# A change to a kernel

A Trainium2 kernel in raw Bass. Each change is traced through the code before it is run; then its result is given, and at the end why.

## The inputs

The reference program's inputs, by name, type and shape:

~~~text
x: float32 [4, 512, 288]
cond_1152: float32 [4, 288]
L0_cond_P: float32 [288, 64]
L0_cond_W: float32 [2016, 288]
L0_cond_b: float32 [2016]
L1_cond_W_qkv: float32 [288, 864]
L1_cond_b_qkv: float32 [864]
L1_cond_W_proj: float32 [288, 288]
L1_cond_b_proj: float32 [288]
L1_cond_W_fc1: float32 [288, 1152]
L1_cond_b_fc1: float32 [1152]
L1_cond_W_fc2: float32 [1152, 288]
L1_cond_b_fc2: float32 [288]
L1_cond_W_ada: float32 [288, 1728]
L1_cond_b_ada: float32 [1728]
L2_cond_w_qkv: float32 [288, 864]
L2_cond_b_qkv: float32 [864]
L2_cond_w_proj: float32 [288, 288]
L2_cond_b_proj: float32 [288]
L2_cond_qn_g: float32 [18]
L2_cond_qn_b: float32 [18]
L2_cond_kn_g: float32 [18]
L2_cond_kn_b: float32 [18]
L2_cond_w1: float32 [288, 1152]
L2_cond_b1: float32 [1152]
L2_cond_w2: float32 [1152, 288]
L2_cond_b2: float32 [288]
L2_cond_w_ada: float32 [288, 1728]
L2_cond_b_ada: float32 [1728]
L3_cond_w_adaln: float32 [288, 1728]
L3_cond_b_adaln: float32 [1728]
L3_cond_w_qkv: float32 [288, 864]
L3_cond_b_qkv: float32 [864]
L3_cond_w_proj: float32 [288, 288]
L3_cond_b_proj: float32 [288]
L3_cond_w_gate: float32 [288, 4]
L3_cond_w1: float32 [4, 288, 1152]
L3_cond_b1: float32 [4, 1152]
L3_cond_w2: float32 [4, 1152, 288]
L3_cond_b2: float32 [4, 288]
~~~

## The kernel

This version passes the check below. Parts that the changes do not touch are left out, as marked.

~~~python
from contextlib import ExitStack
import math
import numpy as np
import concourse.bass as bass
from concourse import mybir
F32 = mybir.dt.float32
F32R = mybir.dt.float32r
U32 = mybir.dt.uint32
ALU = mybir.AluOpType
ACT = mybir.ActivationFunctionType
AX = mybir.AxisListType.X
B, N, C = 4, 512, 288
# ... lines 13 to 15 left out
LAYERS = 3
# ... lines 17 to 20 left out
QROWS = (126, 126, 126, 126, 72)
# ... lines 22 to 33 left out
LAST, SEL = LAYERS - 1, B - 1
# ... lines 35 to 76 left out
def attention_window(l, b):
# ... lines 78 to 88 left out
    if y < B:
        if l != 1:
            out += [(t, "place", l, y, g) for g, t in enumerate((8, 16, 24, 32))]
            out += [(t, "qk", l, y, j) for j, t in enumerate((2, 4, 12, 20, 22))]
            out += [(t, "v", l, y, k) for k, t in enumerate((1, 9, 17, 25))]
        else:
# ... lines 95 to 98 left out
            out += [(t, "qk", l, y, j) for j, t in enumerate((7, 9, 14, 17, 27))]
            out += [(t, "v", l, y, k) for k, t in enumerate((4, 6, 15, 22))]
    if y2 < B:
        out += [(4 + t, "stats1", l, y2, t) for t in range(TT)]
        out += [(12 if l == 1 else 18, "mean1", l, y2, 0)]
        out += [(t, "ln1", l, y2, c) for c, t in enumerate((23, 25, 26) if l == 1 else (26, 27, 29))]
# ... lines 105 to 114 left out
    if b == B - 1:
# ... lines 116 to 119 left out
        out += [(4 + 4 * q, "split", l, first + q, 0) for q in range(6)]
# ... lines 121 to 130 left out
def dense_window(l, v):
    n = l + 1
    out = [(4, "fin", l, v - 1, 0)] if v > 0 else []
    if v == 0:
        out += leaving(l)
        out += [(8, "load", l, PIECE["wq", n, 0, 2], 0)]
        for c in range(3):
            out += [(4 + 5 * c, "centre", n, c, 0)] if n == 1 else []
            out += [(5 + 5 * c, "split", n, PIECE["wq", n, 0, c], 0)]
        out += [(17, "bias", n, 0, 0)]
    if v == 1:
# ... lines 142 to 145 left out
        out += [(t, "ln1", n, 0, c) for c, t in enumerate((17, 19, 21))]
    if v == 2:
        out += [(0, "vones", n, 0, 0)]
        out += [(t // 2, "stats2", l, 3, t) for t in range(TT)] + [(3, "mean2", l, 3, 0)]
        if n != 1:
            out += [(t, "ln2", l, 3, c) for c, t in enumerate((8, 10, 12))]
            out += [(t, "qk", n, 0, j) for j, t in enumerate((5, 7, 9, 13, 15))]
# ... lines 153 to 155 left out
        else:
# ... lines 157 to 160 left out
            out += [(16, "qk", n, 0, 0), (17, "qk", n, 0, 1)]
            out += [(t, "place", n, 0, g) for g, t in enumerate((20, 25))]
    if v == 3:
        if n != 1:
# ... lines 165 to 168 left out
            out += [(t, "ln1", n, 1, c) for c, t in enumerate((12, 14, 16))]
        else:
            out += [(t, "v", n, 0, t) for t in range(TT)]
            out += [(t, "qk", n, 0, j) for j, t in ((2, 5), (3, 7), (4, 8))]
# ... lines 173 to 175 left out
            out += [(t, "ln1", n, 1, c) for c, t in enumerate((10, 11, 12))]
# ... lines 177 to 186 left out
def grouped_window(l, v):
# ... lines 188 to 191 left out
    if v == 0:
        out += leaving(l)
        for b, gate, turn, power, place, weight, move in ((0, 14, 15, 16, None, 18, None), (1, 17, 19, 21, 22, 23, 30),
                                                          (2, 30, 32, 35, 35, 41, 42), (3, 43, 45, 47, 48, 50, 51)):
            out += [(gate, "gate", l, b, 0), (turn, "gturn", l, b, 0), (power, "gexp", l, b, 0), (weight, "weigh", l, b, 0)]
            if b > 0:
                out += [(place, "rank", l, b, 0), (move, "scatter", l, b, 0)]
        out += [(4, "modrow", l, 1, 0), (12, "mod", l, 1, 0), (18, "modrow", l, 2, 0), (29, "mod", l, 2, 0),
                (31, "modrow", l, 3, 0), (38, "mod", l, 3, 0), (50, "table", l, 0, 0)]
# ... lines 201 to 205 left out
    if v + 1 < WINDOWS[l]:
# ... lines 207 to 209 left out
        out += [(t, "split", l, first + q, 0) for q, t in enumerate((5, 7, 9, 12, 14, 16) if v > 0 else (1, 3, 7, 9, 12, 15))]
        out += [(9 if v > 0 else 16, "side", l, v + 1, 0)]
    if i == -1:
        out += [(4, "xg", l, 0, 0), (14, "ext", l, 0, 0)] + [(11 + 2 * c, "lng", l, 0, c) for c in range(3)]
    if i == 0:
        out += [(6, "init", l, 0, 0)]
    if 0 <= i < GROUPED - 1:
        out += [(1, "xg", l, i + 1, 0), (14, "ext", l, i + 1, 0)] + [(11 + 2 * c, "lng", l, i + 1, c) for c in range(3)]
    if i >= 0:
        out += [(6 + 2 * t, "gsum", l, i, t) for t in range(TT)]
# ... lines 220 to 222 left out
def opening():
# ... lines 224 to 227 left out
    out += [(t, "ln1", 0, 0, c) for c, t in enumerate((5, 6, 7))]
    out += [(t, "qk", 0, 0, j) for j, t in enumerate((8, 9, 13, 14, 18))]
# ... lines 230 to 234 left out
    out += [(t, "ln1", 0, 1, c) for c, t in enumerate((24, 26, 28))]
    return out + [(22, "max", 0, 0, 0)]
def items():
# ... lines 238 to 244 left out
    for t, kind, l, b, k in [x for x in out if x[1] in ("mean1", "mean2")]:
        out += [(t + 3 + (i if TICKS[t][0] == "a" else 0), "scale", l, b, TT * (kind == "mean2") + i) for i in range(TT)]
    return sorted(out, key=lambda x: x[0])
ITEMS = items()
ON_BANK = ("ln1", "ln2", "lng", "qk", "tok", "v", "max", "proj", "gate", "gturn", "rank")
def number(kinds):
    return {tuple(key): n for n, key in enumerate(key for t, *key in ITEMS if key[0] in kinds)}
MISC = number(ON_BANK)
HELD = number(("ln1", "ln2", "lng", "qk"))
HELD_KEYS = list(HELD)
NORM = number(("mean1", "mean2"))
NORM_KEYS = list(NORM)
QKS = number(("qk",))
QK_KEYS = list(QKS)
TOK = number(("tok",))
ROOT = number(("root",))
def row_bank(l, s, i):
    if s >= 2:
        return 3 + (16 * (s - 2) + i) % 3
    if l == 0 and s == 0:
        return (5, 6, 0, 1, 2)[i % 5]
    return 5 + i % 2
def hidden_bank(s):
    return 5 if s == 1 else 4
def piece_window(l, v):
    return v if l == LAST else 0
def row_room(l, s, i):
    k = 16 * s + i
    before = [m for m in range(k) if row_bank(l, m // 16, m % 16) == row_bank(l, s, i)]
    return before[-1] + 1 if before else 0
LAG = {
# ... lines 276 to 287 stand in the diff
    out = [[] for _ in TICKS]
    for t, *key in ITEMS:
        if key[0] not in LAG[engine]:
            continue
        at, parts = t + LAG[engine][key[0]], in_parts(t, key[0], key[1])
        if engine == "PE":
            out[at].append((*key, (0, 1) if not parts else (0,)))
            if parts:
                out[at + 1].append((*key, (1,)))
# ... lines 297 to 302 stand in the diff
    return u % 4 // 2, u % 2, u // 4
def build(nc, a, out):
    with ExitStack() as ctx:
        start = nc.sbuf_base + (-nc.sbuf_base) % 32
        def at(offset, name, shape, dt=F32):
            return nc.alloc_sbuf_tensor_at(name, shape, dt, offset=start + offset)
        ps = ctx.enter_context(nc.psum_tensor("ps", [128, 8, 512], F32))
        sk_rows = nc.dram_tensor("sk_rows", (B, SKP), F32)
        gate_rows = nc.dram_tensor("gate_rows", (LAYERS, B, 2, C), F32).ap()
        heads_t = nc.dram_tensor("heads_t", (B, 2 * H, 2, HD, N), F32).ap()
        mod_rows = nc.dram_tensor("mod_rows", (B, 2, CW), F32).ap()
        tok_rows = nc.dram_tensor("tok_rows", (XROWS, PAY), F32).ap()
        out_rows = out.rearrange("b n c -> (b n) c")
        o_w1, o_w2, o_qk, o_stage, o_wq, o_v, o_hq, o_ot, o_pr, o_raw, o_wp, o_rest = (
            0, 23040, 43776, 76544, 84736, 102016, 112256, 122496, 134784, 151168, 161408, 166016)
        W1 = [at(o_w1, "W1a", [128, 5, FF], F32R), at(o_qk, "W1b", [128, 5, FF], F32R)]
        W2 = [at(o_w2, "W2a", [128, 2, FT, C], F32R), at(o_qk + 23040, "W2b", [128, 2, FT, C], F32R)]
        QK = at(o_qk, "QK", [128, 4, 2, 2, N], F32R)
        stage = at(o_stage, "stage", [126, 2, 2, N], F32R)
# ... lines 322 to 357 left out
        X = rest("X", [128, B * TT, C])
        gsum = X[:, TT:2 * TT, :]
        res = [X[:, TT * (2 + z):TT * (3 + z), :] for z in range(2)]
        ident = rest("ident", [128, 128])
        ada = rest("ada", [128, LAYERS, 3, 4, B])
# ... lines 363 to 366 left out
        shift = rest("shift", [128, TT])
# ... lines 368 to 371 left out
        act32 = rest("act32", [128, 2, N])
# ... lines 373 to 406 left out
        earlier = at(o_qvar, "earlier", [128, 128])
# ... lines 408 to 413 left out
        before = rest("before", [128, 4])
# ... lines 415 to 422 left out
        spots = {"low": [o_qk + 20736, o_wq], "high": [o_v, o_raw], "late": [o_gbc, o_qkcol]}
# ... lines 424 to 442 left out
        BB = early("low", "BB", [128, 2, 2, D])
        Psb = early("low", "Psb", [128, 3, D])
        ccol = early("low", "ccol", [128, 3, B])
        cexp = early("low", "cexp", [128, 3, B])
        csil = early("low", "csil", [128, 3, 32])
        GT = early("low", "GT", [128, 2 * D])
        under = early("low", "under", [128, D + LEAD])
        lagged = early("low", "lagged", [128, D + LEAD])
        unit4 = early("low", "unit4", [128, D])
        below = early("low", "below", [128, D])
        shifted = early("low", "shifted", [128, D])
        unit = early("low", "unit", [128, D])
        unit2 = early("low", "unit2", [128, D])
        mask = early("low", "mask", [128, D])
        pick = early("low", "pick", [128, 16])
        RG = early("low", "RG", [128, 4, D + LEAD])
        G2 = early("low", "G2", [128, 4, 2 * D])
        W = early("low", "W", [128, 2 * D])
        SH = early("low", "SH", [128, D + LEAD])
        roots = early("low", "roots", [128, D + LEAD, 2])
        rootd = early("low", "rootd", [128, D])
        NB = early("low", "NB", [128, D])
        small = early("low", "small", [128, 8])
        halves = early("low", "halves", [128, 2])
        RT = early("low", "RT", [128, D])
        Up = early("low", "Up", [128, 2, D])
        X1 = early("low", "X1", [128, 2, D])
        def half(b):
            return slice(D * (b % 2), D * (b % 2) + D)
        def sem(name):
            return ctx.enter_context(nc.semaphore(name))
# ... lines 474 to 486 left out
        dve_done = sem("dve_done")
# ... lines 488 to 519 left out
        raw_lo = sem("raw_lo")
        bias_set = sem("bias_set")
        sums = sem("sums")
        centred = sem("centred")
        wp_in = sem("wp_in")
        col_in = sem("col_in")
        agate_in = [sem(f"agate_in{z}") for z in range(2)]
        mlp_in = sem("mlp_in")
        b2_in = sem("b2_in")
        wg_hi = sem("wg_hi")
        wg_lo = sem("wg_lo")
        ones_set = sem("ones_set")
        vones_set = sem("vones_set")
        var_ready = sem("var_ready")
        rstd_ready = sem("rstd_ready")
        xn_part = sem("xn_part")
        xn_ready = sem("xn_ready")
# ... lines 537 to 542 stand in the diff
        root_set = sem("root_set")
        inv_set = sem("inv_set")
        qn_ready = sem("qn_ready")
        heads_out = [sem(f"heads_out{j}") for j in range(QT)]
        qk_in = [sem(f"qk_in{g}") for g in range(4)]
        mrow_in = [sem(f"mrow_in{z}") for z in range(2)]
        a_full = sem("a_full")
        a_free = sem("a_free")
        b_full = sem("b_full")
        b_free = sem("b_free")
        av_done = sem("av_done")
        o_out = sem("o_out")
        o_rec = sem("o_rec")
        o_mul = sem("o_mul")
        ot_ready = sem("ot_ready")
        proj_done = sem("proj_done")
        f_full = sem("f_full")
# ... lines 560 to 587 left out
        def step():
            steps[0] += 1
            return steps[0]
# ... lines 591 to 594 left out
        def phase_end(eng):
            eng.sem_inc(phase_over, 1)
        def parts(dst, c):
            if c < 2:
                return dst[:, c, :], dst[:, 2 + c, :], slice(0, 128)
            return dst[0:96, 4, :], dst[32:64, 4, :], slice(32, 64)
        def bc3(ap, n):
            return ap.unsqueeze(1).broadcast_to([ap.shape[0], n, ap.shape[1]])
        def target(kind, l, i):
            return hq(i) if kind == "ln1" else hm(l, i) if kind == "ln2" else tile_x(i)
        def hq_over(l, b):
            ends = [("v", l, b, TT - 1), ("tok", l, b, 2 * TT - 1) if l == 1 else ("qk", l, b, QT - 1)]
            return max(MISC[k] for k in ends) + 1
        def proj_over(l, b):
            return MISC["proj", l, b, TT - 1] + 1
# ... lines 610 to 635 left out
        def _(sp):
# ... lines 637 to 662 left out
            def load_piece(n):
# ... lines 664 to 666 left out
                if n == THREE + 2:
                    sp.wait_ge(misc_full, proj_over(LAST, B - 1))
                if kind == "w1" and l == 1 and c == 0:
                    sp.wait_ge(misc_full, MISC["qk", 1, B - 1, QT - 1] + 1)
# ... lines 671 to 719 left out
            def spill(l, b, j):
                key = ("qk", l, b, j)
                sp.wait_ge(low_done, HELD[key] + 1)
                z, n = QKS[key] % 2, QROWS[j] // HD
                for part in range(2):
                    sp.dma_start(heads_t[b, 7 * j:7 * j + n, part],
                                 stage[0:QROWS[j], z, part, :].bitcast(F32)).then_inc(heads_out[j], 16)
            def place(l, b, g):
# ... lines 728 to 735 left out
                for qk in range(2):
                    for half in range(2):
                        h, r = 8 * g + 4 * qk + 2 * half, HALF * half
                        both, single = (0, QR2) if qk == 0 else (QR1, 0)
                        sp.dma_start(QK[r + both:r + both + 2 * HD, g, qk, :, :].bitcast(F32),
                                     heads_t[b, h:h + 2].rearrange("h p d n -> (p d) h n")).then_inc(qk_in[g], 16)
                        sp.dma_start(QK[r + single:r + single + HD, g, qk, :, :].bitcast(F32),
# ... lines 743 to 751 left out
            def place_max(l, s):
                m = STEPS * l + s
                sp.wait_ge(misc_free, MISC["max", l, s, 0] + 1)
# ... lines 755 to 758 left out
            def load_rows(kind, l, b):
# ... lines 760 to 762 left out
                elif kind == "agate":
# ... lines 764 to 767 left out
                    if n >= 2:
                        sp.wait_ge(misc_free, proj_over(*divmod(n - 2, B)))
# ... lines 770 to 780 left out
                else:
                    sp.wait_ge(misc_full, proj_over(l, B - 1))
                    if l == LAST:
                        sp.wait_ge(misc_free, proj_over(l, B - 1))
                    sp.dma_start(b2_at(l, 0), wide(a[f"b2_{l}"][0:1])).then_inc(b2_in, 16)
            def mod_load(b):
                sp.wait_ge(mod_out, 96)
                if b == 1:
                    sp.wait_ge(misc_full, hq_over(LAST, B - 1))
# ... lines 790 to 793 left out
            def tile_load(l, v):
                sp.wait_ge(xs_out, ALL_XS)
                if v >= 2:
                    sp.wait_ge(misc_full, MISC["lng", l, v - 2, 2] + 1)
# ... lines 798 to 811 left out
            def side_load(l, v):
                sp.wait_ge(misc_free, proj_over(l, B - 1))
# ... lines 814 to 820 left out
            for todo in agenda("SP"):
                for kind, l, i, k in todo:
                    if kind == "qk":
# ... lines 824 to 846 left out
        def _(pool):
# ... lines 848 to 878 left out
            pool.tensor_tensor(mask[:, :], below[:, :], unit[:, :], ALU.subtract).then_inc(consts, 1)
# ... lines 880 to 911 left out
            def low_weights(n):
                hi, lo, rows, low, src = weights(n)
                pool.wait_ge(raw_hi, n + 1)
                high = hi if low.start == 0 else hi[64:low.stop]
                pool.tensor_tensor(lo, src[low], high.bitcast(F32), ALU.subtract).then_inc(raw_lo, 1)
# ... lines 917 to 923 left out
            def norm(key):
# ... lines 925 to 930 left out
                pool.tensor_tensor(shift[:, :], mv[:, :, 0], rstd[:, :], ALU.mult).then_inc(pool_done, 1)
                pool.wait_ge(pool_done, pool_step())
                pool.tensor_scalar(shift[:, :], shift[:, :], -1.0, None, ALU.mult).then_inc(rstd_ready, 1)
                pool.wait_ge(rstd_ready, i + 1)
            def per_head(x):
                return x.unsqueeze(2).broadcast_to([x.shape[0], x.shape[1], HD])
            def work(kind, l, i, k):
                key = (kind, l, i, k)
                if kind == "ones":
                    if l == 0:
                        pool.memset(HQ[BROW:BROW + 2, 4, :].bitcast(F32), 1.0).then_inc(ones_set, 1)
                        pool.wait_ge(ones_set, 1)
                    else:
                        pool.wait_ge(misc_full, proj_over(l - 1, B - 1))
                    pool.memset(HQ0[BROW:BROW + 2, 4, :].bitcast(F32), 1.0).then_inc(ones_set, 1)
                    pool.wait_ge(ones_set, l + 2)
                elif kind == "vones":
                    if l > 0:
                        pool.wait_ge(f_full, FT * (WBASE[l - 1] + 2))
                    pool.memset(V[:, :, :, :], 1.0).then_inc(vones_set, 1)
                    pool.wait_ge(vones_set, l + 1)
# ... lines 952 to 957 stand in the diff
                        z, rows = QKS[key] % 2, slice(0, QROWS[k])
                        hi, lo = stage[rows, z, 0, :], stage[rows, z, 1, :]
                    else:
                        hi, lo, rows = parts(target(kind, l, i), k)
                        hi = hi if k < 2 else hi[32:64]
                    pool.tensor_tensor(lo, act32[rows, h % 2, :], hi.bitcast(F32), ALU.subtract).then_inc(low_done, 1)
                    pool.wait_ge(low_done, h + 1)
                elif kind == "out":
                    n = STEPS * l + i
                    pool.wait_ge(o_rec, n + 1)
                    pool.tensor_tensor(oTok[:, :, :], oTok[:, :, :],
                                       rsum[:, :].unsqueeze(2).broadcast_to([128, 16, 32]), ALU.mult).then_inc(o_mul, 1)
                    pool.wait_ge(o_mul, n + 1)
                elif kind == "proj":
                    p = STEPS * l + 4 * i + k
                    pool.wait_ge(misc_free, MISC[key] + 1)
                    pool.tensor_tensor(X[:, TT * i + k, :], X[:, TT * i + k, :], ptmp[:, p % 2, :], ALU.add).then_inc(proj_done, 1)
                    pool.wait_ge(proj_done, p + 1)
                elif kind == "tok":
                    n = TOK[key]
                    x = QN[:, k % TT, C * (k // TT):C * (k // TT) + C]
                    pool.wait_ge(misc_free, MISC[key] + 1)
# ... lines 980 to 990 left out
                elif kind == "centre":
# ... lines 992 to 996 left out
                    pool.tensor_tensor(x, x, per_head(csum[rows]), ALU.subtract).then_inc(centred, 1)
                    pool.wait_ge(centred, i + 1)
                elif kind == "split":
# ... lines 1000 to 1038 left out
                elif kind == "wg":
# ... lines 1040 to 1042 left out
                    for c in range(2):
                        pool.tensor_tensor(Wg[:, 2 + c, :], rawg[:, c, :], Wg[:, c, :].bitcast(F32), ALU.subtract).then_inc(wg_lo, 1)
                        pool.wait_ge(wg_lo, c + 1)
                    pool.tensor_tensor(Wg[64:96, 4, :], rawg[64:96, 2, :], Wg[64:96, 4, :].bitcast(F32), ALU.subtract).then_inc(wg_lo, 1)
# ... lines 1047 to 1061 left out
        def _(dve):
# ... lines 1063 to 1090 left out
            def column(j):
# ... lines 1092 to 1101 left out
                dve.tensor_scalar(sh, alpha, 0.0, 0.5, ALU.is_ge, ALU.subtract).then_inc(dve_done, 1)
# ... lines 1103 to 1126 left out
            def low_third(n, k):
                hi, lo, rows, low, src = weights(n)
                dve.wait_ge(raw_hi, n + 1)
                high, at = (hi if low.start == 0 else hi[64:low.stop]), slice(C * k, C * k + C)
                ins = dve.tensor_tensor(lo[:, at], src[low][:, at], high[:, at].bitcast(F32), ALU.subtract)
# ... lines 1132 to 1142 left out
            for j in range(D + LEAD):
                column(j)
                for slot, kind, *args in BACKGROUND:
# ... lines 1146 to 1153 left out
                    if kind == "split" and slot == j:
# ... lines 1155 to 1171 left out
            def negmax_unit(l, s, i):
                n = 16 * (STEPS * l + s) + i
                m = STEPS * l + s
                if i == 0 and m >= 2:
                    dve.wait_ge(misc_full, MISC["max", (m - 2) // STEPS, (m - 2) % STEPS, 0] + 1)
# ... lines 1177 to 1181 left out
            def finish(l, v):
# ... lines 1183 to 1192 left out
                if l == LAST and v >= FRONT:
# ... lines 1194 to 1196 left out
                    for t in range(TT):
                        dve.wait_ge(acc_free, TT * U + t + 1)
                        dve.tensor_tensor(res[i % 2][:, t, :], rowt[:, t, :], gsum[:, t, :], ALU.mult).then_inc(res_ready, 1)
                    return
                if l < LAST:
                    return
                b, e = 0, expert_of(v)
                dve.wait_ge(acc_free, TT * (U + 1))
                dve.wait_ge(mlp_in, mlp_in_total(LAST))
                dve.tensor_tensor(rowt[:, :, :], rowt[:, :, :], bc3(gbc[:, b, :], TT), ALU.mult).then_inc(dve_done, 1)
                dve.wait_ge(dve_done, step())
                for t in range(TT):
                    ins = dve.scalar_tensor_tensor(out=X[:, TT * b + t, :], in0=rowt[:, t, :], scalar=cw[:, t, e:e + 1],
                                                   in1=X[:, TT * b + t, :], op0=ALU.mult, op1=ALU.add)
                    if e == EXPERTS[l] - 1:
                        ins.then_inc(out_ready, 1)
                    else:
# ... lines 1214 to 1219 stand in the diff
                if i >= 2:
                    dve.wait_ge(ys_out, 16 * TT * (i - 1))
                dve.tensor_copy(ids[:, i % 2, :], side[:, :, 7]).then_inc(dve_done, 1)
                step()
                weight = side[:, :, 0]
                if i > 0:
                    dve.tensor_scalar(mine[:, :], tidx[:, 0:4], where[:, 0, i - 1:i], 1.0, ALU.subtract, ALU.is_equal).then_inc(dve_done, 1)
                    dve.wait_ge(dve_done, step())
                    dve.tensor_tensor(seen[:, 0], side[:, :, 0:4], bc3(mine[:, :], TT), ALU.mult).then_inc(dve_done, 1)
                    dve.wait_ge(dve_done, step())
                    dve.tensor_reduce(cwt[:, :], seen[:, 0], AX, ALU.add).then_inc(dve_done, 1)
                    dve.wait_ge(dve_done, step())
                    weight = cwt[:, :]
                dve.tensor_tensor(wgt[:, i % 2], side[:, :, 4:7], weight.unsqueeze(2).broadcast_to([128, TT, SEL]),
                                  ALU.mult).then_inc(dve_done, 1)
                dve.wait_ge(dve_done, step())
                dve.sem_inc(ext_ready, 1)
            def gates(l, i, t):
# ... lines 1238 to 1241 left out
                dve.tensor_scalar(gsum[:, t, :], gbc[:, 1, :], wgt[:, i % 2, t, 0:1], None, ALU.mult).then_inc(dve_done, 1)
                dve.wait_ge(dve_done, step())
                for j in range(1, SEL):
                    dve.scalar_tensor_tensor(out=gsum[:, t, :], in0=gbc[:, j + 1, :], scalar=wgt[:, i % 2, t, j:j + 1],
                                             in1=gsum[:, t, :], op0=ALU.mult, op1=ALU.add).then_inc(dve_done, 1)
                    dve.wait_ge(dve_done, step())
            def rank(l, b):
                n, j = MISC["rank", l, b, 0], b - 1
                dve.wait_ge(misc_full, n + 1)
# ... lines 1251 to 1253 left out
                dve.tensor_tensor(place_in[:, j], ps[:, 7, 0:4 * TT].rearrange("p (t e) -> p t e", e=4),
                                  bc3(ebase[:, :], TT), ALU.add).then_inc(misc_free, 1)
                dve.tensor_scalar(pen[:, j], chosen[:, :, :], FAR, FAR, ALU.mult, ALU.subtract).then_inc(dve_done, 1)
                dve.wait_ge(dve_done, step())
                dve.wait_ge(misc_free, n + 1)
                for r, (op, best) in enumerate(((ALU.subtract, ALU.min), (ALU.add, ALU.max))):
# ... lines 1260 to 1268 left out
            def modulate(l, b):
# ... lines 1270 to 1272 left out
                dve.wait_ge(misc_full, hq_over(l, B - 1))
# ... lines 1274 to 1284 left out
            def table():
# ... lines 1286 to 1318 left out
            def choose(l, b):
                n = MISC["gturn", l, b, 0]
                dve.wait_ge(misc_full, n + 1)
                if b > 1:
                    dve.wait_ge(misc_full, MISC["rank", l, b - 1, 0] + 1)
                dve.tensor_copy(lg[:, :, :], ps[:, 7, 0:4 * TT].rearrange("p (t e) -> p t e", e=4)).then_inc(misc_free, 1)
                dve.wait_ge(misc_free, n + 1)
                dve.tensor_reduce(top[:, 0, :], lg[:, :, :], AX, ALU.max).then_inc(dve_done, 1)
                dve.wait_ge(dve_done, step())
                dve.tensor_tensor(tmp4[:, 0, :, :], lg[:, :, :],
                                  top[:, 0, :].unsqueeze(2).broadcast_to([128, TT, 4]), ALU.subtract).then_inc(logits, 1)
# ... lines 1330 to 1340 left out
                dve.tensor_tensor(c[1], w(0, 1), w(1, 2), ALU.subtract).then_inc(dve_done, 1)
# ... lines 1342 to 1349 left out
                dve.tensor_tensor(c[1], c[1], w(1, 3), ALU.subtract).then_inc(dve_done, 1)
                step()
                dve.tensor_tensor(c[2], c[2], w(2, 3), ALU.subtract).then_inc(dve_done, 1)
# ... lines 1353 to 1369 left out
                dve.sem_inc(chosen_set, 1)
            def weigh(b):
# ... lines 1372 to 1385 left out
            def work(kind, l, i, k):
# ... lines 1387 to 1411 left out
                elif kind == "out":
# ... lines 1413 to 1416 left out
                    if i == 0:
                        dve.wait_ge(misc_full, hq_over(l, 0))
# ... lines 1419 to 1421 left out
                elif kind == "turn":
                    n = STEPS * l + i
                    dve.wait_ge(o_mul, n + 1)
                    if n >= 5:
                        dve.wait_ge(misc_full, proj_over((n - 5) // STEPS, (n - 5) % STEPS // 4))
                    dve.transpose(oT[:, n % 5, :], oTok[:, :, :].rearrange("p c e -> p (c e)")).then_inc(ot_ready, 1)
                elif kind == "v":
# ... lines 1429 to 1432 left out
                    dve.wait_ge(misc_full, MISC[key] + 1)
                    dve.tensor_copy(V[:, i % 2, k, 0:H * VW].rearrange("p (h e) -> p h e", e=VW)[:, :, 0:HD],
                                    ps[:, 7, 0:C].rearrange("p (h e) -> p h e", e=HD)).then_inc(misc_free, 1)
                elif kind == "proj":
# ... lines 1437 to 1441 left out
                    dve.wait_ge(misc_full, MISC[key] + 1)
                    dve.tensor_tensor(ptmp[:, p % 2, :], ps[:, 7, 0:C], agate[:, n % 2, :], ALU.mult).then_inc(misc_free, 1)
# ... lines 1444 to 1477 left out
                elif kind == "fin":
                    finish(l, i)
                elif kind == "split":
                    if i >= PIECE["w1", LAST, 1, 0]:
                        hi, lo, rows, low, src = weights(i)
                        dve.wait_ge(raw_lo, i)
                        dve.wait_ge(raw_hi, i + 1)
                        high = hi if low.start == 0 else hi[64:low.stop]
                        dve.tensor_tensor(lo, src[low], high.bitcast(F32), ALU.subtract).then_inc(raw_lo, 1)
                elif kind == "gturn":
                    choose(l, i)
                elif kind == "mod":
                    modulate(l, i)
                elif kind == "rank":
                    rank(l, i)
                elif kind == "table":
# ... lines 1494 to 1499 stand in the diff
                    weigh(i)
            todo = agenda("DVE")
            for tick, (what, l, s, u) in enumerate(TICKS):
                if what == "m" and u == 0 and 1 <= s <= WINDOWS[l] * FT:
                    n = FT * WBASE[l] + s - 1
                    dve.wait_ge(f_free, n + 1)
                    if n >= 3:
                        back_done(n - 3)
                    dve.tensor_copy(G[:, n % 3, 0, :], g32[:, n % 2, :]).then_inc(g_hi, 1)
                    dve.wait_ge(g_hi, n + 1)
                    dve.tensor_tensor(G[:, n % 3, 1, :], g32[:, n % 2, :], G[:, n % 3, 0, :].bitcast(F32),
                                      ALU.subtract).then_inc(g_lo, 1)
                first = [key for key in todo[tick] if what != "a" or key[0] == "out"]
                for key in first:
                    work(*key)
                if what == "a" and s + 2 < STEPS:
# ... lines 1516 to 1521 left out
        def _(act):
            def high_weights(n):
# ... lines 1524 to 1528 left out
                if kind == "wq" and l > 0:
                    act.wait_ge(misc_full, hq_over(l - 1, B - 1))
# ... lines 1531 to 1536 left out
                hi, lo, rows, low, src = weights(n)
                act.activation(hi, src[rows], ACT.Copy).then_inc(raw_hi, 1)
            def bias_row(l):
                n = PIECE["wq", l, 0, 2]
                act.wait_ge(raw_lo, n + 1)
                act.activation(WQ[BROW:BROW + 1, 4, :], raw[BROW:BROW + 1, n % 2, 0:3 * C], ACT.Copy).then_inc(bias_set, 1)
            act.wait_ge(p_in, 16 * 4)
            act.activation(cexp[:, :, :], ccol[:, :, :], ACT.Exp, scale=-1.0).then_inc(silu_exp, 1)
            def row_scale(t):
# ... lines 1546 to 1548 left out
                act.activation(G2[D:128, t % 4, p + 1:D + LEAD], RG[D:128, t % 4, p + 1:D + LEAD], ACT.Copy,
                               scale=roots[D:128, p, 1:2]).then_inc(g_scaled, 1)
            def skew_copy():
                act.wait_ge(skew_mm, 1)
                act.activation(skrow[:, :], ps[:, 6, :], ACT.Copy).then_inc(skew_ev, 1)
            def skew_spread():
                act.wait_ge(skew_sum, 1)
                sc = 2.0 ** -SQUARINGS
                for i, x in enumerate((sc, -sc)):
                    ins = act.activation(EX[:, 0, i], Up[:, :, :], ACT.Copy, scale=x / DEGREE)
                ins.then_inc(exp_ev, 1)
                for i, x in enumerate((sc, -sc)):
                    act.activation(BB[:, i], Up[:, :, :], ACT.Copy, scale=x).then_inc(skew_done, 1)
            def y_copy(p):
                act.wait_ge(y_mm, p + 1)
                act.activation(YT[:, p, :], ps[:, 5, :], ACT.Copy).then_inc(y_ev, 1)
            def exp_copy(r):
                k = 1.0 / (DEGREE - 1 - r) if r < DEGREE - 1 else 1.0
                act.wait_ge(exp_mm, 2 * r + 2)
                act.activation(EX[:, (r + 1) % 2].rearrange("p x b j -> p (x b j)"), ps[:, 6, 0:4 * D], ACT.Copy, scale=k).then_inc(exp_ev, 1)
            def row_copy(l):
# ... lines 1570 to 1573 left out
                act.activation(arow[:, l % 2, :], ps[:, 5, 0:AW], ACT.Copy).then_inc(arow_ev, 1)
            def column_copy(l):
                act.wait_ge(turn_mm, l + 1)
                act.activation(ada[:, l, 0:2].rearrange("p c v b -> p (c v b)"), ps[:, 4, 0:8 * B], ACT.Copy)
                act.activation(ada[0:96, l, 2].rearrange("p v b -> p (v b)"), ps[0:96, 4, 8 * B:12 * B], ACT.Copy).then_inc(turn_ev, 1)
            def last_part(kind, args):
                return {"y": (1, 2), "skew": (1, 2), "arow": (1, 2)}.get(kind, ()) in ((), tuple(args[-2:]))
            background = dict(y=lambda p, n, c: y_copy(p), exp=exp_copy, skew=lambda n, c: skew_copy(),
                              turn=lambda: skew_spread(), high=high_weights, bias=bias_row,
# ... lines 1583 to 1589 left out
            for n, dst in enumerate((X1, Mid)):
                for z in range(2):
                    act.wait_ge(mid_mm, 2 * n + z + 1)
                    act.activation(dst[half(z)].rearrange("p b j -> p (b j)"), ps[half(z), z, 0:2 * D], ACT.Copy).then_inc(mid_ev, 1)
            phase_end(act)
            act.wait_ge(phase_over, 5)
            def hold(key):
                h = HELD[key]
                if h >= 2:
                    act.wait_ge(low_done, h - 1)
                return act32[:, h % 2, :]
            def scale_rows(key, t):
                i, (kind, l, b, k) = NORM[key], key
                if t == 0:
                    act.wait_ge(rstd_ready, i + 1)
                    if i > 0:
                        what, pl, pb, pk = NORM_KEYS[i - 1]
                        act.wait_ge(misc_full, MISC["ln" + what[-1], pl, pb, 2] + 1)
                        if what == "mean2" and pl == LAST and pb > 0:
                            act.wait_ge(mod_done, pb)
                act.activation(xn[:, t, 0:C], X[:, TT * b + t, :], ACT.Identity, bias=shift[:, t:t + 1],
                               scale=rstd[:, t:t + 1]).then_inc(xn_part, 1)
# ... lines 1612 to 1614 left out
                act.activation(xn[:, :, C:C + 64].rearrange("p t (r c) -> p t r c", r=2),
                               xn[:, :, C - 32:C].unsqueeze(2).broadcast_to([128, TT, 2, 32]), ACT.Copy).then_inc(xn_ready, 1)
            def room(kind, l, b):
                if kind == "ln1":
                    if b == 0 and l > 0:
                        act.wait_ge(misc_full, proj_over(l - 1, B - 1))
                    elif b == 1 and l > 0:
                        act.wait_ge(f_full, FT * (WBASE[l - 1] + 3))
                    elif b > 1:
                        act.wait_ge(misc_full, hq_over(l, b - 1))
                elif kind == "lng":
                    if b < 2:
                        act.wait_ge(misc_full, MISC["gate", l, b + 2, 0] + 1)
                    else:
                        act.wait_ge(f_full, FT * (WBASE[l] + FRONT + b - 1))
                elif b == 0:
                    act.wait_ge(misc_full, hq_over(l, B - 1))
# ... lines 1632 to 1638 left out
                elif b == 2:
                    act.wait_ge(misc_full, proj_over(l, B - 1))
                else:
                    act.wait_ge(misc_full, MISC["gate", l, 1, 0] + 1)
            def work(kind, l, i, k):
                key = (kind, l, i, k)
                if kind == "ym":
                    for z in range(2):
                        act.wait_ge(ym_mm, 2 * i + z + 1)
                        act.activation(YM[half(z), i, :], ps[half(z), 6 * z, :], ACT.Copy).then_inc(ym_ev, 1)
                    return
                if kind == "split":
                    high_weights(i)
                    return
                if kind == "bias":
                    bias_row(l)
                    return
                if kind == "scale":
# ... lines 1657 to 1662 left out
                if kind == "wg":
                    act.wait_ge(mlp_in, mlp_in_total(l))
                    for c in range(2):
                        act.activation(Wg[:, c, :], rawg[:, c, :], ACT.Copy).then_inc(wg_hi, 1)
                    act.activation(Wg[0:96, 4, :], rawg[0:96, 2, :], ACT.Copy).then_inc(wg_hi, 1)
                    return
                bank = ps[:, 7, :]
                if kind == "max":
                    m = STEPS * l + i
                    act.wait_ge(misc_full, MISC[key] + 1)
                    if m >= 2:
                        act.wait_ge(mrow_in[m % 2], 64 * (m // 2))
                    act.activation(mrow[:, m % 2, :], bank[0:16, 0:128], ACT.Copy).then_inc(misc_free, 1)
                elif kind == "tok":
                    if i == 0:
                        act.wait_ge(raw_lo, PIECE["wq", l, 0, 2] + 1)
                    else:
                        act.wait_ge(misc_full, MISC["qk", l, i - 1, 2 if k < TT else QT - 1] + 1)
                    act.wait_ge(misc_full, MISC[key] + 1)
                    act.activation(QN[:, k % TT, C * (k // TT):C * (k // TT) + C], bank[:, 0:C], ACT.Copy).then_inc(misc_free, 1)
                elif kind == "gate":
                    if i == 0:
                        act.wait_ge(ot_ready, STEPS * (l + 1))
                    else:
                        act.wait_ge(misc_full, MISC["gturn", l, i - 1, 0] + 1)
                    act.wait_ge(misc_full, MISC[key] + 1)
                    act.activation(lgT, bank[0:4], ACT.Copy).then_inc(misc_free, 1)
                elif kind == "lng":
                    if k == 0:
                        room(kind, l, i)
                    rows = 128 if k < 2 else 96
                    dst = hold(key)
                    act.wait_ge(misc_full, MISC[key] + 1)
                    act.activation(dst[0:rows], bank[0:rows], ACT.Copy)
                    act.activation(parts(target(kind, l, i), k)[0], bank[0:rows], ACT.Copy).then_inc(misc_free, 1)
                elif kind in ("ln1", "ln2"):
                    if k == 0:
# ... lines 1700 to 1705 stand in the diff
                    act.activation(parts(target(kind, l, i), k)[0], bank[0:rows], ACT.Identity,
                                   bias=shift, scale=scale).then_inc(misc_free, 1)
                else:
                    rows, q = QROWS[k], QKS[key]
# ... lines 1710 to 1715 stand in the diff
                        act.wait_ge(col_in, 16)
                        bias, scale = qkcol[0:rows, k, 1:2], qkcol[0:rows, k, 0:1]
                        act.activation(dst[0:rows], bank[0:rows], ACT.Identity, bias=bias, scale=scale)
                        act.activation(stage[0:rows, q % 2, 0, :], bank[0:rows], ACT.Identity,
                                       bias=bias, scale=scale).then_inc(misc_free, 1)
                    else:
                        act.activation(dst[0:rows], bank[0:rows], ACT.Copy)
                        act.activation(stage[0:rows, q % 2, 0, :], bank[0:rows], ACT.Copy).then_inc(misc_free, 1)
            def exp_unit(l, s, u):
                n, v = 16 * (STEPS * l + s) + u, 4 * (STEPS * l + s) + u // 4
                act.wait_ge(b_full, n + 1)
                if u % 4 == 0 and v >= 2:
                    act.wait_ge(av_done, v - 1)
                pair, half, t = key_unit(u)
                act.activation(Pr[:, t % 2, 2 * half + pair, :], ps[:, (16 * s + u) % 3, :], ACT.Exp, scale=SCALE).then_inc(b_free, 1)
            def gelu_tile(l, s):
# ... lines 1732 to 1741 left out
                act.activation(g32[:, n % 2, :], ps[:, hidden_bank(s), :], ACT.Gelu if l == 1 else ACT.Gelu_apprx_tanh,
                               bias=b1col[:, v % 4 if l == LAST else 0, ft:ft + 1]).then_inc(f_free, 1)
# ... lines 1744 to 1753 left out
        def _(pe):
# ... lines 1755 to 1856 left out
            def seven(o, lhs, rhs, rows, parts=(0, 1)):
                for p in range(0 if 0 in parts else 4, 7 if 1 in parts else 4):
# ... lines 1859 to 1898 left out
            def values(l, s, t):
                n = STEPS * l + s
                pe.wait_ge(b_free, 16 * n + 4 * t + 4)
                if t == 0:
                    pe.wait_ge(misc_free, MISC["v", l, s // 4, TT - 1] + 1)
# ... lines 1904 to 1912 left out
            def hidden(l, s):
# ... lines 1914 to 1916 left out
                if ft == 0:
                    pe.wait_ge(low_done, HELD[key] + 1)
# ... lines 1919 to 1945 left out
            def work(kind, l, i, k, parts):
# ... lines 1947 to 1952 left out
                    pe.wait_ge(mid_ev, 4)
                    pe.wait_ge(y_ev, 2)
                    pe.wait_ge(turn_ev, LAYERS)
                    if i > 0:
                        pe.wait_ge(l0_done, TT + 3)
                    for z in range(2):
                        mm(ps[half(z), 6 * z, :], Mid[half(z), i, :], YT[half(z), i, :], start=True, stop=True).then_inc(ym_mm, 1)
                    return
                if kind == "l0":
                    for z, t in ((0, 0), (0, 1), (0, 2), (1, 0), (0, 3), (1, 1), (1, 2), (1, 3)):
                        pe.wait_ge(ym_ev, 2 * i + (1 if (z, t) in ((0, 0), (0, 1), (0, 2)) else 2))
                        if i > 0:
                            pe.wait_ge(l0_done, 2 * TT)
                        if (z, t) == (1, 3):
                            pe.wait_ge(l0_done, (2 * i + 1) * TT + 1)
                        mm(ps[:, turn_bank(z, t), 0:C], YM[half(z), i, 128 * t:128 * t + 128], PT[half(z), :],
                           start=True, stop=True).then_inc(l0_mm[z], 1)
# ... lines 1970 to 1977 stand in the diff
                    for t in range(TT):
                        ins = pe.transpose(bank[0:rows, 128 * t:128 * t + 128], XG[i % 2][:, t, 128 * k:128 * k + rows], ident[:, :])
                elif kind == "rank":
                    pe.wait_ge(chosen_set, i)
                    pe.wait_ge(setup_done, 16)
                    ones = onecol[:, 0:1].broadcast_to([128, 128])
                    mm(bank[:, 0:4 * TT], earlier[:, :], chosen[:, :, :].rearrange("p t e -> p (t e)"), start=True, stop=False)
                    ins = mm(bank[:, 0:4 * TT], ones, prev[:, 0:TT, :].rearrange("p t e -> p (t e)"), start=False, stop=True)
                    if i == SEL:
                        ins = mm(bank[:, 4 * TT:4 * TT + 4], ones, prev[:, TT, :], start=True, stop=True)
                elif kind in ("ln1", "ln2"):
                    pe.wait_ge(xn_ready, NORM["mean" + kind[-1], l, i, 0] + 1)
                    rows = 128 if k < 2 else 96
                    for t in range(TT):
                        ins = pe.transpose(bank[0:rows, 128 * t:128 * t + 128], xn[:, t, 128 * k:128 * k + rows], ident[:, :])
                elif kind == "qk" and l == 1:
                    pe.wait_ge(qn_ready, TT * (ROOT["root", l, i, 0 if k < 2 else 1] + 1))
                    for t in range(TT):
                        ins = pe.transpose(bank[0:QROWS[k], 128 * t:128 * t + 128], QN[:, t, 126 * k:126 * k + QROWS[k]], ident[:, :])
                elif kind in ("qk", "tok", "v"):
                    pe.wait_ge(low_done, HELD["ln1", l, i, 2] + 1)
# ... lines 1999 to 2001 left out
                    if kind == "qk":
                        ins = seven(bank[0:QROWS[k]], lambda w, h, r: WQ[0:r, w, 126 * k:126 * k + QROWS[k]],
                                    lambda w, h, r: x[0:r, h, :], QROWK, parts)
                    else:
                        t, c = (k % TT, C * (k // TT)) if kind == "tok" else (k, 2 * C)
                        ins = seven(bank[:, 0:C], lambda w, h, r: x[0:r, h, 128 * t:128 * t + 128],
                                    lambda w, h, r: WQ[0:r, w, c:c + C], QROWK)
                elif kind == "max":
                    pe.wait_ge(a_free, 16 * (STEPS * l + i + 1))
                    ins = pe.transpose(bank[0:16, 0:128], negmax[:, (STEPS * l + i) % 2, :, :].rearrange("p h t -> p (h t)"), ident[:, :])
                elif kind == "proj":
                    pe.wait_ge(wp_in, 16 * (l + 1))
                    pe.wait_ge(ot_ready, STEPS * l + 4 * i + 4)
                    for g in range(0 if 0 in parts else 2, 4 if 1 in parts else 2):
                        ins = mm(bank[:, 0:C], oT[:, (STEPS * l + 4 * i + g) % 5, 128 * k:128 * k + 128], WP[:, g, :],
                                 start=g == 0, stop=g == 3)
                elif kind == "gturn":
                    pe.wait_ge(misc_free, MISC["gate", l, i, 0] + 1)
                    for t in range(TT):
                        ins = mm(bank[:, 4 * t:4 * t + 4], lgT[:, 128 * t:128 * t + 128], ident[0:4, 0:4], start=True, stop=True)
                else:
                    pe.wait_ge(low_done, HELD["ln2", l, i, 2] + 1)
                    pe.wait_ge(wg_lo, 3)
                    x = hm(l, i)
                    ins = seven(bank[0:4], lambda w, h, r: Wg[0:r, w, :], lambda w, h, r: x[0:r, h, :], KROWS)
                if 1 in parts:
                    ins.then_inc(misc_full, 1)
# ... lines 2029 to 2051 left out
def background_work():
    parts = [(n, c) for n in range(2) for c in range(3)]
    fixed = [(5 + i, "skew", *part) for i, part in enumerate(parts)] + [(16, "turn")]
    fixed += [(20 + 2 * r, "exp", r) for r in range(ROUNDS)]
    fixed += [(t, "high", n) for n, t in enumerate((27, 31, 45))] + [(t + 2 * k, "split", n, k) for n, t in enumerate((28, 34, 48)) for k in range(3)]
    fixed += [(55, "bias", 0)]
    free = [slot for slot in range(11, D + LEAD) if slot not in {slot for slot, kind, *args in fixed if kind in ("turn", "exp")}]
    rest = [("y", p, *part) for p in range(2) for part in parts]
    for l in range(LAYERS):
        rest += [("arow", l, *part) for part in parts] + [("acol", l)]
# ... lines 2062 to 2065 left out
def layout(inputs):
    g = {k: np.asarray(v) for k, v in inputs.items()}
    L = (dict(ada="L1_cond_W_ada", ba="L1_cond_b_ada", wq="L1_cond_W_qkv", bq="L1_cond_b_qkv", wp="L1_cond_W_proj",
              bp="L1_cond_b_proj", w1="L1_cond_W_fc1", b1="L1_cond_b_fc1", w2="L1_cond_W_fc2", b2="L1_cond_b_fc2"),
         dict(ada="L2_cond_w_ada", ba="L2_cond_b_ada", wq="L2_cond_w_qkv", bq="L2_cond_b_qkv", wp="L2_cond_w_proj",
              bp="L2_cond_b_proj", w1="L2_cond_w1", b1="L2_cond_b1", w2="L2_cond_w2", b2="L2_cond_b2"),
         dict(ada="L3_cond_w_adaln", ba="L3_cond_b_adaln", wq="L3_cond_w_qkv", bq="L3_cond_b_qkv",
# ... lines 2073 to 2082 left out
    for c, rows in enumerate((128, 128, 32)):
        o["cond"][:rows, c, :] = g["cond_1152"].T[128 * c:128 * c + rows]
    heads = [(0, 4 * (j // 8) + j % 8) if j % 8 < 4 else (1, 4 * (j // 8) + j % 8 - 4) for j in range(2 * H)]
    order = np.array([C * qk + HD * h + d for qk, h in heads for d in range(HD)] + list(range(2 * C, 3 * C)))
# ... lines 2087 to 2091 left out
    for j, (qk, h) in enumerate(heads):
        rows = slice(HD * (j % 7), HD * (j % 7) + HD)
        o["qkcol"][rows, j // 7, 0] = g["L2_cond_kn_g" if qk else "L2_cond_qn_g"]
        o["qkcol"][rows, j // 7, 1] = g["L2_cond_kn_b" if qk else "L2_cond_qn_b"]
    for l in range(LAYERS):
        n = L[l]
        for q, v in enumerate((0, 1, 3, 4)):
            gate = C * (2 if q < 2 else 5) + C // 2 * (q % 2)
            columns = np.r_[C * v:C * v + C, gate:gate + C // 2]
            o["ada_w"][l, :C, AW * q:AW * q + AW] = g[n["ada"]][:, columns]
# ... lines 2102 to 2126 left out
~~~

## The check

Each version is built for the chip and then run in the instruction-level simulator with its race detector on. The run must end, and the outputs must be finite and agree with the reference within bounds. A version can fail by a data race, a semaphore race, a deadlock, NaN or inf, wrong values, a read of memory that it has not written, or a refusal by the build. The simulator fills memory that was never written with NaN and refuses most reads of bytes that still belong to an earlier tile.

## Change 1, to the kernel above

~~~diff
--- before.py
+++ after.py
@@ -276,12 +276,15 @@
     "PE": dict(ym=0, l0=0, ln1=0, ln2=0, qk=0, tok=0, v=0, max=0, proj=0, gate=0, gturn=0, rank=0, lng=0, warm=0),
     "ACT": dict(ym=0, scale=0, root=1, ln1=0, ln2=0, lng=0, gate=0, qk=0, tok=0, max=0, split=0, bias=0, wg=0),
     "DVE": dict(add=0, inverse=0, stats1=0, stats2=0, mean1=0, mean2=0, v=0, proj=0, out=0, turn=0, warm=0, var=0, root=0, centre=0, fin=0,
-                gturn=0, weigh=0, rank=0, table=0, mod=0, split=1, ext=0, gsum=0),
+                gturn=0, weigh=0, rank=0, table=0, mod=0, split=1, ext=0, gsum=0, ln1=0, qk=0),
     "POOL": dict(gexp=0, setup=0, scatter=0, yadd=0, mean1=1, mean2=1, ln1=1, ln2=1, lng=1, qk=1, out=1, proj=1, tok=1, root=3, split=1, centre=1, fin=1, wg=1,
                  ones=0, vones=0),
     "SP": dict(onerow=0, qk=2, max=1, place=0, load=0, wp=0, agate=0, mlpc=0, b2=0,
                modrow=0, xg=0, side=0, init=0),
 }
+def alone(key):
+    kind, l, b, k = key
+    return (l, b) == (0, 0) and (kind == "ln1" or kind == "qk" and k < 2)
 def in_parts(t, kind, l):
     return TICKS[t][0] == "a" and (kind == "proj" or kind == "qk" and l != 1)
 def agenda(engine):
@@ -297,6 +300,8 @@
         else:
             out[min(at + parts, len(TICKS) - 1)].append(tuple(key))
     return out
+def spare_bank(key):
+    return 3 if key == ("ln1", 0, 0, 1) else 7
 def query_unit(i):
     return i // 8, 1 - i % 2, i % 8 // 2
 def key_unit(u):
@@ -537,6 +542,7 @@
         misc_full = sem("misc_full")
         misc_free = sem("misc_free")
         low_done = sem("low_done")
+        rounded = sem("rounded")
         tok_sq = sem("tok_sq")
         tok_var = sem("tok_var")
         var_set = sem("var_set")
@@ -952,6 +958,8 @@
                 elif kind in ("mean1", "mean2"):
                     norm(key)
                 elif kind in ("ln1", "ln2", "lng", "qk"):
+                    if alone(key):
+                        return
                     h = HELD[key]
                     pool.wait_ge(misc_free, MISC[key] + 1)
                     if kind == "qk":
@@ -1214,6 +1222,27 @@
                         ins.then_inc(dve_done, 1)
                         step()
                 dve.wait_ge(dve_done, steps[0])
+            def remainder(key):
+                (kind, l, i, k), h = key, HELD[key]
+                bank = ps[:, spare_bank(key), :]
+                dve.wait_ge(misc_full, MISC[key] + 1)
+                if kind == "ln1":
+                    rows = 128 if k < 2 else 96
+                    shift, scale = ada[0:rows, l, k, 0, i:i + 1], ada[0:rows, l, k, 1, i:i + 1]
+                    hi, lo, low = parts(target(kind, l, i), k)
+                    hi = hi if k < 2 else hi[32:64]
+                    dve.tensor_scalar(act32[0:rows, h % 2, :], bank[0:rows], scale, shift, ALU.mult, ALU.add).then_inc(dve_done, 1)
+                    dve.wait_ge(dve_done, step())
+                    dve.wait_ge(rounded, h + 1)
+                    dve.sem_inc(misc_free, 1)
+                    dve.tensor_tensor(lo, act32[low, h % 2, :], hi.bitcast(F32), ALU.subtract).then_inc(low_done, 1)
+                    return
+                rows, z = QROWS[k], QKS[key] % 2
+                dve.wait_ge(rounded, h + 1)
+                dve.tensor_tensor(stage[0:rows, z, 1, :], bank[0:rows], stage[0:rows, z, 0, :].bitcast(F32),
+                                  ALU.subtract).then_inc(low_done, 1)
+                dve.wait_ge(low_done, h + 1)
+                dve.sem_inc(misc_free, 1)
             def extras(l, i):
                 side = XG[i % 2][:, :, CW:PAY]
                 dve.wait_ge(xg_in[i % 2], 16 * (i // 2 + 1))
@@ -1494,6 +1523,9 @@
                     table()
                 elif kind == "ext":
                     extras(l, i)
+                elif kind in ("ln1", "qk"):
+                    if alone(key):
+                        remainder(key)
                 elif kind == "gsum":
                     gates(l, i, k)
                 else:
@@ -1700,6 +1732,11 @@
                         room(kind, l, i)
                     rows, v = 128 if k < 2 else 96, 0 if kind == "ln1" else 2
                     shift, scale = ada[0:rows, l, k, v, i:i + 1], ada[0:rows, l, k, v + 1, i:i + 1]
+                    if alone(key):
+                        act.wait_ge(misc_full, MISC[key] + 1)
+                        act.activation(parts(target(kind, l, i), k)[0], ps[0:rows, spare_bank(key), :], ACT.Identity,
+                                       bias=shift, scale=scale).then_inc(rounded, 1)
+                        return
                     dst = hold(key)
                     act.wait_ge(misc_full, MISC[key] + 1)
                     act.activation(dst[0:rows], bank[0:rows], ACT.Identity, bias=shift, scale=scale)
@@ -1710,6 +1747,10 @@
                     if q >= 2:
                         _, pl, pb, pj = QK_KEYS[q - 2]
                         act.wait_ge(heads_out[pj], 32 * (B * pl + pb + 1))
+                    if alone(key):
+                        act.wait_ge(misc_full, MISC[key] + 1)
+                        act.activation(stage[0:rows, q % 2, 0, :], bank[0:rows], ACT.Copy).then_inc(rounded, 1)
+                        return
                     dst = hold(key)
                     act.wait_ge(misc_full, MISC[key] + 1)
                     if l == 1:
@@ -1970,8 +2011,8 @@
                     return
                 n = MISC[key]
                 if n > 0 and 0 in parts:
-                    pe.wait_ge(misc_free, n)
-                bank = ps[:, 7, :]
+                    pe.wait_ge(misc_free, n - 1 if alone(key) and kind == "ln1" and k > 0 else n)
+                bank = ps[:, spare_bank(key), :]
                 if kind == "lng":
                     pe.wait_ge(xg_in[i % 2], 16 * (i // 2 + 1))
                     rows = 128 if k < 2 else 96
~~~

### Trace

1. The hunks in order:
- `LAG["DVE"]` gains `ln1=0, qk=0`, and `alone(key)` marks ln1 chunks 0 to 2 and qk tiles 0 and 1 of layer 0, batch 0.
- `spare_bank` returns PSUM bank 3 for ln1 chunk 1 and bank 7 for everything else.
- A new semaphore `rounded` appears.
- Pool returns early for alone keys.
- DVE gets `remainder`, touching `act32`, HQ0, `stage`, banks 7 and 3, `misc_free`, `low_done`, `dve_done`.
- DVE's `work` dispatches ln1 and qk.
- ACT's ln1 and qk get alone branches that write only the high part and increment `rounded`.
- PE takes the spare bank and, for alone ln1 with k > 0, waits for `n - 1`.

2. Numbering. `opening` places ln1 (0,0) at ticks 5, 6, 7 and qk at 8, 9, 13, 14, 18. Batch 1's ln1 starts at tick 24. So HELD is 0, 1, 2 for ln1 and 3, 4, 5, 6, 7 for qk. No earlier bank item is printed, though lines 230 to 234 are left out. The alone keys are thus h = 0..4, consecutive, and ACT increments `rounded` once for each in that order. `dve.wait_ge(rounded, h + 1)` therefore names the right increment.

3. PE waits. Is bank 7 or 3 overwritten before it is read? Take MISC = 0, 1, 2 for ln1. Chunk 0 has no wait and writes bank 7. Chunk 1 asks for `misc_free >= 0` and writes bank 3. Chunk 2 asks for `misc_free >= 1` and writes bank 7 again. The first increment is DVE's `sem_inc(misc_free, 1)` for chunk 0, after `dve_done` shows its tensor_scalar complete and `rounded >= 1` shows ACT's read complete. qk 0 waits for 3, so all three chunks have been read. qk 1 waits for 4, and qk 2 for a count that includes qk 1. DVE alone makes the first five increments, in program order, so no count is met by a different key. Closed.

4. `low_done`. DVE now makes the first five increments and Pool makes the sixth. Can Pool's come early? Pool at h = 5 waits `misc_free >= MISC+1`. ACT gives that increment after PE's qk 2, and PE's qk 2 waits for qk 1's `misc_free`. DVE releases that only after `dve.wait_ge(low_done, h + 1)` with h = 4, so the value is already 5. For ln1, `misc_free` goes up before the subtraction, but qk waits `low_done >= HELD["ln1",0,0,2]+1 = 3`, and those three increments come from DVE's FIFO. Ordered.

5. `act32`. h = 0 writes slot 0, h = 1 slot 1, h = 2 slot 0. The h = 0 subtraction reads slot 0 before h = 2 overwrites it. VectorE is strict FIFO, and the h = 1 `dve.wait_ge(dve_done, step())` lies between the two. RAW is covered too: each subtraction follows a wait for its own tensor_scalar. At h = 5 ACT's `hold` waits `low_done >= 4`, which covers slot 1's last reader, h = 1; at h = 6 it waits for 5, which covers h = 2. qk 0 and qk 1 do not use `act32`.

6. Operands. Chunk 2: `parts` gives hi `dst[0:96, 4]`, cut to `hi[32:64]`, and lo is `dst[32:64, 4]`, the same bytes, subtracted in place after `rounded`. Inputs `act32[32:64]` and hi start in the same quadrant, as they do for chunks 0 and 1 at partition 0. The qk form reads one PSUM tensor, `bank[0:rows]`, and one SBUF tensor with rows = 126. The pointer scalars are `[rows, 1]` fp32. `scale*x + shift` matches ACT's Identity up to rounding, and lo carries the difference, so values agree. `ada` was written before `phase_over`.

7. Stage. SP's `spill` waits `low_done >= HELD+1`. For qk 0 that follows DVE's write of part 1, which itself followed `rounded`, hence ACT's write of part 0. Tiles q = 2 and later still wait for `heads_out`. Closed.

8. Do ACT and DVE read one bank together? In ln1 both wait for the same `misc_full` count. ACT then reads `ps[0:rows, spare_bank(key), :]` while DVE's tensor_scalar reads the same bank; DVE's `rounded` wait comes only afterwards. Nothing orders these two reads. The Trainium skill's PSUM page says two engines on one bank and quadrant collide, reads against reads included. In qk the `rounded` wait comes before the DVE read, so only ln1 is exposed. Both accesses are reads: no value depends on their order in a memory model, though a bank-conflict check that counts reads would refuse all three chunks. This remains the principal risk.

9. Bank 3's other users. At l = 0, s = 0, `row_bank` gives 5, 6, 0, 1, 2, and bank 3 is reached by rows only from s = 2. `l0` writes `turn_bank(z, t)`, whose definition is left out, as are the l0 ticks, so overlap cannot be decided. For later row units, PE is the writer after its own qk work, which waits on `misc_free >= 3`, so chunk 1's readers are done.

10. Deadlock. DVE now blocks at tick 5 for PE's transpose and ACT's copy. Those need `xn_ready`, built from Pool's `rstd_ready` and DVE's earlier `mean1`. ACT's branch waits only `misc_full` and `room`, which for b = 0, l = 0 adds nothing. PE's chunk 2 needs DVE's chunk 0 only, so no cycle appears in the printed lines. For non-alone keys DVE's new agenda entry does nothing. Pool's early return removes its `low_done` waits for h < 5, but its next wait, `misc_free` for h = 5, implies them.

11. Weighing. Counts, slots and releases agree for all five keys, and no write is unordered with a read. The riskiest new access is the simultaneous ACT and DVE read of bank 7 or 3 in ln1. No line orders it; the release of the bank to PE is closed by `dve.wait_ge(rounded, h + 1)` ahead of `sem_inc(misc_free, 1)`. Since it is a pair of reads with no write, the likelier result is a pass; a bank conflict is the main alternative, and unseen use of bank 3 the next.

Verdict before the run: it passes the check (chance of passing: 60 in 100).

### Result

The version failed with a data race.

~~~text
PsumBankConflict: PSUM bank conflict (core 0): Activation READ(ps) and the earlier DVE READ(ps) both use PSUM bank 7, partitions 0-31, and nothing orders them: the earlier instruction is DVE instruction #591 and engine Activation is only synchronized with DVE instructions through #587.
Prior Instruction I-5172 : DVE TensorScalarPtr wait:S[misc_full]>=1 out=[dt.float32@act32_85_set:[[1024, 128], [1, 512]]] in=[dt.float32@ps_set+3584:[[4096, 128], [1, 512]], dt.float32@ada_75_set+4:[[144, 128], [1, 1]], dt.float32@ada_75_set:[[144, 128], [1, 1]]] op0=AluOpType.mult reverse0=False op1=AluOpType.add reverse1=False apply_transpose=False is_tensor_scalar_addr=False is_scalar_tensor_tensor=False is_tensor_tensor_scan=False negate_second_output=False  update:S[dve_done]++1
Current Instruction I-10344 : ACT Activation wait:S[misc_full]>=1 out=[dt.float32r@HQ0_58_set:[[2560, 128], [1, 512]]] in=[dt.float32@ps_set+3584:[[4096, 128], [1, 512]], dt.float32@ada_75_set:[[144, 128], [1, 1]], dt.float32@ada_75_set+4:[[144, 128], [1, 1]], 0] func=ActivationFunctionType.Identity  update:S[rounded]++1
~~~

## Trying a fix

Step 8 found it: with h = 0 both engines wait only for misc_full>=1, so DVE #591 and the Activation read bank 7, partitions 0-31, unordered; #587 predates it. The rounded wait must precede DVE's read, as in qk; this covers chunks 0 to 2, including bank 3.

~~~diff
--- before.py
+++ after.py
@@ -1232,7 +1232,7 @@
                     hi, lo, low = parts(target(kind, l, i), k)
                     hi = hi if k < 2 else hi[32:64]
+                    dve.wait_ge(rounded, h + 1)
                     dve.tensor_scalar(act32[0:rows, h % 2, :], bank[0:rows], scale, shift, ALU.mult, ALU.add).then_inc(dve_done, 1)
                     dve.wait_ge(dve_done, step())
-                    dve.wait_ge(rounded, h + 1)
                     dve.sem_inc(misc_free, 1)
                     dve.tensor_tensor(lo, act32[low, h % 2, :], hi.bitcast(F32), ALU.subtract).then_inc(low_done, 1)
~~~

ACT increments rounded when its read completes, so DVE's tensor_scalar now starts afterwards, and misc_free still rises only after both reads. Counts do not change, and ACT's alone branch waits for nothing that DVE makes later in remainder, so no new cycle appears. The remaining risk is a fault hidden behind this one, chiefly another user of bank 3 in the left-out l0 lines. Chance of passing: 80 in 100.

The patched version passed the check.

The run confirms that the moved wait removes the conflict; the patched version was not run on a chip. The patch cures the fault and gives up only the overlap of the two ln1 reads. The cause's "must precede DVE's read" is too strong: either order of the reads would do, so a wait in ACT's alone branch on DVE's completed read could serve too.

## Why change 1 failed

The deciding rule comes from the Trainium skill's PSUM page: two engines on one bank and quadrant conflict, reads against reads included. A count that releases both readers does not order one before the other. Before the change ACT was the only ln1 reader of the bank; Pool worked from `act32`, which is not in PSUM.

A run on a chip would go wrong if the two reads overlap, which the shared wait allows: the page measured ScalarE-read with VectorE-read as `PSUM_COLLISION`, status 1004, with mostly wrong data in colliding reads. This kernel on a chip: not run.

The trace in hindsight. Step 8 found the exact pair, gave the rule "reads against reads included" and wrote "Nothing orders these two reads". It then fell back on "no value depends on their order in a memory model". That assumed the conflict check might count only pairs with a write. The rule just cited, and the measured ScalarE-read with VectorE-read case, already say otherwise.

Step 11 repeated the error: "Since it is a pair of reads with no write, the likelier result is a pass". The contrast with qk, noted in step 8, settled it: ln1 was exposed on bank 7 for chunks 0 and 2 and on bank 3 for chunk 1.

The message's `misc_full>=1` bears out the MISC = 0 that step 3 takes for the first key; it says nothing of the other counts in steps 2 to 5. The patched version passed, so the check found neither a deadlock nor the conflict over bank 3 that step 9 left open.

To carry over. When a change makes a second engine access a PSUM bank in a 32-partition quadrant that another engine also accesses, check that a wait orders the two accesses, even if both are reads; two reads there released by the same semaphore count, with nothing else ordering them, are a bank conflict.
